# A change to a kernel

A Trainium2 kernel in Tile for eight cores. Each change is traced through the code before it is run; then its result is given, and at the end why.

## The inputs

From the reference program:

~~~python
kernel_name = 'mk_seq_postln_d1_jaxref_r8_ce12b5'
_drawn_inputs = setup_float32
def setup_float32(seed: int=0):
    np.random.seed(seed)
    _w = jnp.asarray
    def _L0_attn_setup():
        import jax, jax.numpy as jnp
        import numpy as np
        LN_EPS = 1e-05
        DENOM_EPS = 1e-06
        NUM_HEADS = 16
        def _layer_norm(x, gamma, beta):
            mu = jnp.mean(x, axis=-1, keepdims=True)
            var = jnp.mean(jnp.square(x - mu), axis=-1, keepdims=True)
            return (x - mu) * jax.lax.rsqrt(var + LN_EPS) * gamma + beta
        key = jax.random.key(0)
        k1, k2, k3 = jax.random.split(key, 3)
        B, L, D = (4, 512, 128)
        x = jax.random.normal(k1, (B, L, D), dtype=jnp.float32)
        gamma = jnp.ones((D,), dtype=jnp.float32)
        beta = jnp.zeros((D,), dtype=jnp.float32)
        Wqkv = jax.random.normal(k2, (D, 3 * D), dtype=jnp.float32) / np.sqrt(D)
        Wout = jax.random.normal(k3, (D, D), dtype=jnp.float32) / np.sqrt(D)
        return {'x': x, 'gamma': gamma, 'beta': beta, 'Wqkv': Wqkv, 'Wout': Wout}
    _L0_attn_in = _L0_attn_setup()
    def _L0_ffn_setup():
        import jax, jax.numpy as jnp
        import numpy as np
        B, S, D, E, F = (2, 256, 128, 14, 256)
        key = jax.random.key(0)
        k = jax.random.split(key, 4)
        h = jax.random.normal(k[0], (B, S, D), dtype=jnp.float32)
        router_w = jax.random.normal(k[1], (D, E), dtype=jnp.float32) * 0.02
        w1 = jax.random.uniform(k[2], (E, D, F), dtype=jnp.float32, minval=-1.0, maxval=1.0) * float(np.sqrt(6.0 / D))
        w2 = jax.random.uniform(k[3], (E, F, D), dtype=jnp.float32, minval=-1.0, maxval=1.0) * float(np.sqrt(6.0 / F))
        b1 = jnp.zeros((E, F), dtype=jnp.float32)
        b2 = jnp.zeros((E, D), dtype=jnp.float32)
        return {'h': h, 'router_w': router_w, 'w1': w1, 'b1': b1, 'w2': w2, 'b2': b2}
    _L0_ffn_in = _L0_ffn_setup()
    _d = {'L0_attn_x': _L0_attn_in['x'], 'L0_attn_gamma': _L0_attn_in['gamma'], 'L0_attn_beta': _L0_attn_in['beta'], 'L0_attn_Wqkv': _L0_attn_in['Wqkv'], 'L0_attn_Wout': _L0_attn_in['Wout'], 'L0_ffn_router_w': _L0_ffn_in['router_w'], 'L0_ffn_w1': _L0_ffn_in['w1'], 'L0_ffn_b1': _L0_ffn_in['b1'], 'L0_ffn_w2': _L0_ffn_in['w2'], 'L0_ffn_b2': _L0_ffn_in['b2']}
    _x0 = _d['L0_attn_x']
    _d['L0_attn_x'] = jax.random.normal(jax.random.fold_in(jax.random.key(0), 1), (2, 1024, 128), dtype=_x0.dtype)
    del _x0
    return _d
def setup_float32(seed=0):
    import zlib
    import numpy as np
    out = dict(_drawn_inputs(seed))
    spreads = {'L0_attn_gamma': (1.0, 0.6),
     'L0_attn_beta': (0.0, 0.1),
     'L0_ffn_b1': (0.0, 0.784),
     'L0_ffn_b2': (0.0, 0.769)}
    factors = {}
    for name, (base, spread) in spreads.items():
        noise = np.random.default_rng([zlib.crc32(name.encode()), seed]).standard_normal(out[name].shape)
        drawn = base * np.exp(spread * noise) if base else spread * noise
        out[name] = jnp.asarray(drawn.astype(out[name].dtype))
    for name, factor in factors.items():
        out[name] = (out[name] * factor).astype(out[name].dtype)
    return out
def setup_inputs():
    return {k: jnp.asarray(v).astype(jnp.bfloat16) for k, v in setup_float32(0).items()}
~~~

## The kernel

This version passes the check below.

~~~python
import numpy as np
from contextlib import ExitStack
from concourse import mybir, bass
from concourse.libnrt import logical_to_physical_core_id, get_dma_mask_from_physical, PhysicalAddress
ACT = mybir.ActivationFunctionType
ALU = mybir.AluOpType
X = mybir.AxisListType.X
bf = mybir.dt.bfloat16
f32 = mybir.dt.float32
E, F, D, H, HD = 14, 256, 128, 16, 8
L = D - 1
W = (11, 1, 1, 0, 0, 1, 0, 8, 2)
def input_shard_spec():
    return {"L0_attn_x": ("core_a", ("core_b", "hbm"), None)}
def kernel(tc, ins, outs):
    nc = tc.nc
    x = ins["L0_attn_x"][:, :, :]
    gamma = ins["L0_attn_gamma"][:]
    beta = ins["L0_attn_beta"][:]
    wqkv = ins["L0_attn_Wqkv"][:, :]
    wout = ins["L0_attn_Wout"][:, :]
    wr = ins["L0_ffn_router_w"][:, :]
    w1 = ins["L0_ffn_w1"][:, :, :]
    b1 = ins["L0_ffn_b1"][:, :]
    w2 = ins["L0_ffn_w2"][:, :, :]
    b2 = ins["L0_ffn_b2"][:, :]
    out = outs[0][:, :, :]
    stack = ExitStack()
    G = [list(range(8))]
    V, S, T, GP = nc.vector, nc.scalar, nc.tensor, nc.gpsimd
    with (
        tc.sbuf_pool(name="sb", bufs=1) as P,
        tc.sbuf_pool(name="hidp", bufs=12) as HP,
        tc.psum_pool(name="ps", bufs=1) as PS,
        tc.manual_schedule(),
    ):
        def sb(shape, dt, name):
            return P.tile(shape, dt, name=name)
        def bank(b, name, n=128, dt=f32):
            return PS.tile([128, n], dt, name=name, offset=2048 * b)
        xb = sb([128, 2, D], bf, "xb")
        wq_s = sb([128, 3 * D], bf, "wq_s")
        wg = sb([128, 3 * D], bf, "wg")
        gam = sb([128, 1], bf, "gam")
        bet = sb([128, 1], bf, "bet")
        wo_s = sb([128, D], bf, "wo_s")
        w1raw = sb([128, E, F], bf, "w1raw")
        w1p = sb([128, E, F], bf, "w1p")
        w2s = sb([128, E, 2, D], bf, "w2s")
        wr_s = sb([128, E], bf, "wr_s")
        b2_s = sb([128, D], bf, "b2_s")
        GP.memset(b2_s[:], 0.0)
        nc.sync.dma_start(out=xb[:, 0, :], in_=x[0, 0:128, :])
        nc.sync.dma_start(out=xb[:, 1, :], in_=x[0, 128:256, :])
        nc.sync.dma_start(out=wq_s[:], in_=wqkv)
        nc.sync.dma_start(out=gam[:], in_=gamma.unsqueeze(1), allow_slow_non_contiguous=True)
        nc.sync.dma_start(out=bet[:], in_=beta.unsqueeze(1), allow_slow_non_contiguous=True)
        S.preload_act_table_set("natural_log_exp_and_others")
        def load_w1(a, b):
            nc.sync.dma_start(out=w1raw[:, a:b, :], in_=w1[a:b].rearrange("e d f -> d e f"))
        load_w1(0, 4)
        load_w1(4, 8)
        nc.sync.dma_start(out=wo_s[:], in_=wout)
        nc.sync.dma_start(out=wr_s[:], in_=wr)
        load_w1(8, E)
        nc.sync.dma_start(out=w1p[L:D, :, :], in_=b1.unsqueeze(0))
        nc.sync.dma_start(out=b2_s[0:E, :], in_=b2)
        ident = sb([128, 128], bf, "ident")
        GP.memset(ident[:], 0.0)
        GP.affine_select(out=ident[:], in_=ident[:], compare_op=ALU.not_equal, fill=1.0, base=0,
                         pattern=[[-1, 128]], channel_multiplier=1)
        m16 = sb([128, H], f32, "m16")
        GP.memset(m16[:], 1.0)
        GP.affine_select(out=m16[:], in_=m16[:], compare_op=ALU.is_ge, fill=0.0, base=0,
                         pattern=[[-HD, H]], channel_multiplier=1)
        GP.affine_select(out=m16[:], in_=m16[:], compare_op=ALU.is_ge, fill=0.0, base=HD - 1,
                         pattern=[[HD, H]], channel_multiplier=-1)
        cm = sb([128, 128], bf, "cm")
        GP.affine_select(out=cm[:], in_=ident[:], compare_op=ALU.not_equal, fill=-1.0, base=-L,
                         pattern=[[0, 128]], channel_multiplier=1)
        GP.affine_select(out=cm[:], in_=cm[:], compare_op=ALU.not_equal, fill=0.0, base=-2 * L,
                         pattern=[[1, 128]], channel_multiplier=1)
        dmy = sb([128, 256], bf, "dmy")
        V.memset(dmy[:], 0.0)
        pd = bank(5, "pd", 256)
        def warm(n):
            for _ in range(n):
                T.matmul(pd[:], lhsT=dmy[:, 0:128], rhs=dmy[:], start=True, stop=True)
        ones = sb([1, 256], bf, "ones")
        V.memset(ones[:], 1.0)
        neg1 = sb([128, 1], f32, "neg1")
        V.memset(neg1[:], -1.0)
        epsln = sb([128, 1], f32, "epsln")
        V.memset(epsln[:], 1e-5)
        epsd = sb([128, 128], bf, "epsd")
        GP.memset(epsd[:], 0.0)
        left = np.float32(1e-6)
        for r in range(3):
            part = np.float32(np.asarray([left]).view(np.uint32)[0:1].__and__(np.uint32(0xFFFF0000)).view(np.float32)[0])
            GP.memset(epsd[32 * r:32 * r + 1, :], float(part))
            left = np.float32(left - part)
        onesd = sb([128, 256], bf, "onesd")
        GP.memset(onesd[:], 1.0)
        va = [sb([128, H, HD + 1], bf, f"va{j}") for j in range(2)]
        yT = [sb([128, 128], bf, f"yT{j}") for j in range(2)]
        for j in range(2):
            V.memset(va[j][:, :, HD:HD + 1], 1.0)
            V.memset(yT[j][96:128, :], 1.0)
        ident2 = sb([128, 128], bf, "ident2")
        V.tensor_scalar(out=ident2[:], in0=ident[:], scalar1=2.0, scalar2=None, op0=ALU.mult)
        vpid = V.partition_id()
        spid = nc.sync.partition_id()
        GP.tensor_tensor(out=wg[:], in0=wq_s[:], in1=gam[:].to_broadcast([128, 3 * D]), op=ALU.mult)
        pT = [bank(6 + j, f"pT{j}", 128, bf) for j in range(2)]
        pv = [bank(j, f"pv{j}") for j in range(2)]
        pk = [PS.tile([128, 2, D], f32, name=f"pk{j}", offset=2048 * (2 + j)) for j in range(2)]
        pq = bank(4, "pq", 256)
        for j in range(2):
            T.matmul(pk[j][:, 0, :], lhsT=ones[:, 0:128], rhs=ones[:, 0:128], start=True, stop=False)
        T.matmul(pq[:], lhsT=ones[:, 0:128], rhs=ones[:], start=True, stop=False)
        warm(W[0])
        st1 = sb([128, 2, 6], f32, "st1")
        mv1 = sb([128, 2, 2], f32, "mv1")
        rs1 = sb([128, 2], f32, "rs1")
        xc = [sb([128, D], bf, f"xc{j}") for j in range(2)]
        for j in range(2):
            V.bn_stats(out=st1[:, j, :], in_=xb[:, j, :])
            V.bn_aggr(out=mv1[:, j, :], in_=st1[:, j, :])
            S.activation(out=rs1[:, j:j + 1], in_=mv1[:, j, 1:2], func=ACT.Ln, bias=epsln[:])
            S.activation(out=rs1[:, j:j + 1], in_=rs1[:, j:j + 1], func=ACT.Exp, scale=-0.5)
        for j in range(2):
            V.tensor_scalar(out=xc[j][:], in0=xb[:, j, :], scalar1=mv1[:, j, 0:1], scalar2=None, op0=ALU.subtract)
        zed = sb([128, 1024], bf, "zed")
        gat = [nc.dram_tensor(f"gat{j}", [8, 128, 128], bf) for j in range(2)]
        pio = sb([128, 1], f32, "pio")
        nmh = sb([128, 2], bf, "nmh")
        nml = sb([128, 2], bf, "nml")
        nmd = sb([128, 2], f32, "nmd")
        woc = sb([128, D], bf, "woc")
        stw = sb([128, 6], f32, "stw")
        mvw = sb([128, 2], f32, "mvw")
        xh = [sb([128, D], bf, f"xh{j}") for j in range(2)]
        xnT = [sb([128, 128], bf, f"xnT{j}") for j in range(2)]
        def beta_mm(j, kv):
            p, c = (pv[j][:], 2 * D) if kv == "v" else (pk[j][:, 1 if kv == "k" else 0, :], D)
            T.matmul(p, lhsT=bet[:].to_broadcast([128, 128]), rhs=wq_s[:, c:c + D], start=(kv == "v"), stop=False)
        def x_mm(j, kv):
            p, c = (pv[j][:], 2 * D) if kv == "v" else (pk[j][:, 1 if kv == "k" else 0, :], D)
            T.matmul(p, lhsT=xnT[j][:], rhs=wg[:, c:c + D], start=False, stop=(kv != "k"))
        for j in range(2):
            V.tensor_scalar(out=xh[j][:], in0=xc[j][:], scalar1=rs1[:, j:j + 1], scalar2=None, op0=ALU.mult)
            T.transpose(pT[j][:], xh[j][:], ident[:])
            if j == 0:
                beta_mm(0, "k")
                beta_mm(0, "v")
        beta_mm(1, "k")
        for j in range(2):
            V.tensor_copy(xnT[j][:], pT[j][:])
        x_mm(0, "k")
        x_mm(0, "v")
        beta_mm(1, "v")
        x_mm(1, "k")
        beta_mm(0, "k1")
        x_mm(0, "k1")
        x_mm(1, "v")
        beta_mm(1, "k1")
        x_mm(1, "k1")
        T.matmul(pq[:], lhsT=wq_s[:, 0:D], rhs=bet[:].to_broadcast([128, 256]), start=False, stop=False)
        for j in range(2):
            T.matmul(pq[:, j * 128:(j + 1) * 128], lhsT=wg[:, 0:D], rhs=xnT[j][:], start=False, stop=(j == 1))
        pws = {}
        def center(h, b):
            pws[h] = bank(b, f"pw{h}", 512)
            T.matmul(pws[h][:], lhsT=cm[:], rhs=w1raw[:, 2 * h:2 * h + 2, :].rearrange("p e f -> p (e f)"), start=True, stop=True)
        def center_out(eng, h):
            o, i = w1p[0:L, 2 * h:2 * h + 2, :], pws[h][0:L, :].rearrange("p (e f) -> p e f", e=2)
            if eng is S:
                S.activation(out=o, in_=i, func=ACT.Copy)
            else:
                V.tensor_copy(o, i)
        ek = [sb([128, D], bf, f"ek{j}") for j in range(2)]
        ks = [sb([128, D], bf, f"ks{j}") for j in range(2)]
        def vh(j):
            return pv[j][:].rearrange("p (h e) -> p h e", h=H)
        for j in range(2):
            S.activation(out=ek[j][:], in_=pk[j][:, 1, :], func=ACT.Exp)
        S.activation(out=va[1][:, :, 0:HD], in_=vh(1), func=ACT.Copy)
        V.tensor_copy(va[0][:, :, 0:HD], vh(0))
        for j in range(2):
            V.scalar_tensor_tensor(out=ks[j][:], in0=ek[j][:], scalar=1.0, in1=pk[j][:, 0, :], op0=ALU.min, op1=ALU.max)
        center(0, 6)
        pkk = bank(2, "pkk", 36)
        for j in range(2):
            for g in range(4):
                T.matmul(pkk[32 * g:32 * g + 32, :], lhsT=ks[j][:, 32 * g:32 * g + 32], rhs=va[j][:, 4 * g:4 * g + 4, :],
                         start=(j == 0), stop=(j == 1))
        center(1, 7)
        center(2, 0)
        center(3, 1)
        kvc = sb([128, 36], bf, "kvc")
        V.bn_stats(out=stw[:], in_=wo_s[:])
        V.tensor_copy(kvc[:], pkk[:])
        kva = sb([128, 8, 4, 9], bf, "kva")
        with tc.collective(replica_groups=G, shared_outs=[kva[:]], sems=1) as cc:
            inc = cc.remote_dma_broadcast_einops(kva[:].rearrange("p r a e -> p r (a e)"), kvc[:],
                                                 remote_sem=cc.sems[0], repeat="R p f -> S p R f")
            cc.wait_inc(cc.sems[0], inc, acquire=[kva[:]])
        V.memset(w2s[0:1, :, 0, 0:1], 0.0)
        V.bn_aggr(out=mvw[:], in_=stw[:])
        nc.sync.dma_start(out=w2s[:, 0:7], in_=w2[0:7].rearrange("e (p c) d -> p e c d", c=2))
        GP.tensor_scalar(out=nmh[:], in0=mv1[:, :, 0], scalar1=-1.0, scalar2=None, op0=ALU.mult)
        GP.tensor_tensor(out=nmd[:], in0=mv1[:, :, 0], in1=nmh[:], op=ALU.add)
        GP.tensor_scalar(out=nml[:], in0=nmd[:], scalar1=-1.0, scalar2=None, op0=ALU.mult)
        GP.tensor_tensor(out=woc[:], in0=wo_s[:], in1=mvw[:, 0:1].to_broadcast([128, D]), op=ALU.subtract)
        GP.memset(zed[:], 0.0)
        GP.iota(pio[:], pattern=[[0, 1]], base=0, channel_multiplier=1, allow_small_or_imprecise_dtypes=True)
        iob = sb([128, E, 128], bf, "iob")
        GP.iota(iob[:], pattern=[[1, E], [0, 128]], base=0, channel_multiplier=0, allow_small_or_imprecise_dtypes=True)
        for j in range(2):
            nc.sync.dma_start(out=gat[j][:, :, :].flatten().rearrange("(p f) -> p f", p=128), in_=zed[:])
        nc.sync.dma_start(out=w2s[:, 7:14], in_=w2[7:14].rearrange("e (p c) d -> p e c d", c=2))
        eq = sb([128, 256], bf, "eq")
        qT = sb([128, 256], bf, "qT")
        S.activation(out=eq[:], in_=pq[:], func=ACT.Exp, bias=neg1[:])
        center_out(S, 0)
        V.scalar_tensor_tensor(out=qT[:], in0=eq[:], scalar=1.0, in1=pq[:], op0=ALU.min, op1=ALU.max)
        center_out(V, 1)
        center_out(S, 2)
        center_out(S, 3)
        pwr = bank(3, "pwr", E)
        T.matmul(pwr[:], lhsT=cm[:], rhs=wr_s[:], start=True, stop=True)
        center(4, 6)
        center_out(S, 4)
        center(5, 7)
        center(6, 2)
        wrh = sb([128, E], bf, "wrh")
        wrl = sb([128, E], bf, "wrl")
        pden = bank(4, "pden", 256)
        T.matmul(pden[:], lhsT=epsd[:], rhs=onesd[:], start=True, stop=False)
        kvs = sb([128, 4, 9], f32, "kvs")
        mine = kva[:, bass.ds((vpid // 4) * 4, 4)].rearrange("p r a e -> p a e r")
        ksbd = sb([128, 4, 4, HD], bf, "ksbd")
        kvbd = sb([128, 4, 4, HD], bf, "kvbd")
        m44 = m16[:].rearrange("p (g a) -> p g a", g=4).unsqueeze(3).to_broadcast([128, 4, 4, HD])
        V.tensor_reduce(out=kvs[:, :, HD:HD + 1], in_=mine[:, :, HD:HD + 1, :], axis=X, op=ALU.add)
        V.tensor_tensor(out=ksbd[:], in0=kvs[:, :, HD:HD + 1].unsqueeze(1).to_broadcast([128, 4, 4, HD]), in1=m44, op=ALU.mult)
        V.tensor_reduce(out=kvs[:, :, 0:HD], in_=mine[:, :, 0:HD, :], axis=X, op=ALU.add)
        V.tensor_copy(wrh[:], pwr[:])
        V.tensor_tensor(out=kvbd[:], in0=kvs[:, :, 0:HD].unsqueeze(1).to_broadcast([128, 4, 4, HD]), in1=m44, op=ALU.mult)
        T.matmul(pden[:], lhsT=ksbd[:].rearrange("p g a e -> p (g a e)"), rhs=qT[:], start=False, stop=True)
        center_out(V, 5)
        pr = [bank(j, f"pr{j}") for j in range(2)]
        for j in range(2):
            T.matmul(pr[j][:], lhsT=ident2[:], rhs=xb[:, j, :], start=True, stop=False)
            for nm in (nmh, nml):
                T.matmul(pr[j][:], lhsT=ident2[:], rhs=nm[:, j:j + 1].to_broadcast([128, D]), start=False, stop=False)
        pnum = bank(6, "pnum", 256)
        T.matmul(pnum[:], lhsT=kvbd[:].rearrange("p g a e -> p (g a e)"), rhs=qT[:], start=True, stop=True)
        warm(W[6])
        lden = sb([128, 256], f32, "lden")
        rden = sb([128, 256], f32, "rden")
        attT = sb([128, 256], bf, "attT")
        cj = [slice(0, 128), slice(128, 256)]
        st2 = sb([128, 6], f32, "st2")
        mv2 = sb([128, 2], f32, "mv2")
        rs2 = sb([128, 2], f32, "rs2")
        for j in range(2):
            S.activation(out=lden[:, cj[j]], in_=pden[:, cj[j]], func=ACT.Ln)
        for j in range(2):
            S.activation(out=rden[:, cj[j]], in_=lden[:, cj[j]], func=ACT.Exp, scale=-1.0)
        for j in range(2):
            V.tensor_tensor(out=attT[:, cj[j]], in0=pnum[:, cj[j]], in1=rden[:, cj[j]], op=ALU.mult)
            T.matmul(pr[j][:], lhsT=attT[:, cj[j]], rhs=woc[:], start=False, stop=True)
        center_out(S, 6)
        warm(W[7])
        ya = [sb([128, D], bf, f"ya{j}") for j in range(2)]
        pU = [bank(2 + 2 * j, f"pU{j}", 128, bf) for j in range(2)]
        ssq = sb([128, 1], f32, "ssq")
        sqj = sb([128, D], bf, "sqj")
        S.activation(out=sqj[:], in_=pr[0][:], func=ACT.Square, accum_out=ssq[:])
        S.activation(out=rs2[:, 0:1], in_=ssq[:], func=ACT.Ln, scale=1.0 / D, bias=epsln[:])
        S.activation(out=rs2[:, 0:1], in_=rs2[:, 0:1], func=ACT.Exp, scale=-0.5)
        V.bn_stats(out=st2[:], in_=pr[1][:])
        V.tensor_tensor(out=wrl[:], in0=pwr[:], in1=wrh[:], op=ALU.subtract)
        V.bn_aggr(out=mv2[:], in_=st2[:])
        S.activation(out=rs2[:, 1:2], in_=mv2[:, 1:2], func=ACT.Ln, bias=epsln[:])
        S.activation(out=rs2[:, 1:2], in_=rs2[:, 1:2], func=ACT.Exp, scale=-0.5)
        S.preload_act_table_set("gelu_and_others")
        def y_scale(j):
            V.tensor_tensor(out=ya[j][:], in0=pr[j][:], in1=rs2[:, j:j + 1].to_broadcast([128, 128]), op=ALU.mult)
            T.transpose(pU[j][:], ya[j][:], ident[:])
        def y_out(j):
            V.tensor_copy(yT[j][0:L, :], pU[j][0:L, :])
        plog = [bank(3 + 2 * j, f"plog{j}", E) for j in range(2)]
        mx8 = sb([128, 2, 8], f32, "mx8")
        ix8 = sb([128, 2, 8], mybir.dt.uint32, "ix8")
        ixb = sb([128, 2], bf, "ixb")
        lg = sb([128, 2, E], f32, "lg")
        th = sb([128, 2, E], f32, "th")
        dn = sb([128, 2, E + 1], f32, "dn")
        V.memset(dn[:, :, E:E + 1], -1.0 / E)
        pp = sb([128, 2], f32, "pp")
        ixT = sb([128, 256], bf, "ixT")
        ohT = [sb([128, 128], bf, f"ohT{j}") for j in range(2)]
        mk = sb([128, E, 256], bf, "mk")
        GR = [(0, 0, 2), (0, 2, 4), (0, 6, 4), (0, 10, 4), (1, 0, 4), (1, 4, 4), (1, 8, 4), (1, 12, 2)]
        SLOT = [6, 0, 6, 4, 0, 6, 4, 0]
        POOL = (1, 3)
        HALVES = (1, 3, 5, 6)
        NG = len(GR)
        phs, hids = {}, {}
        def logits(j):
            T.matmul(plog[j][:], lhsT=yT[j][:], rhs=wrh[:], start=True, stop=False)
            T.matmul(plog[j][:], lhsT=yT[j][:], rhs=wrl[:], start=False, stop=True)
        def up(g, k0=0, k1=4):
            j, a, n = GR[g]
            ph = phs[g] if k0 else PS.tile([128, 4, 2, 128], f32, name=f"ph{g}", offset=2048 * SLOT[g])
            for k in range(k0, min(n, k1)):
                for c in range(2):
                    T.matmul(ph[:, k, c, :], lhsT=w1p[:, a + k, c::2], rhs=yT[j][:],
                             start=(k % 2 == 0 and c == 0), stop=(k % 2 == 1 and c == 1))
            phs[g] = ph
        def max_idx(j):
            V.max_index(out=ix8[:, j, :], in_max=mx8[:, j, :], in_values=plog[j][:])
        def index_T(j):
            pix = bank(4 - 2 * j, f"pix{j}")
            T.matmul(pix[:], lhsT=ixb[:, j:j + 1].to_broadcast([128, 128]), rhs=ident[:], start=True, stop=True)
            return pix
        def gelu(g):
            j, a, n = GR[g]
            hid = HP.tile([128, 4, 2, 128], bf, name="hid", tag="hid")
            S.activation(out=hid[:, 0:n], in_=phs[g][:, 0:n], func=ACT.Gelu)
            hids[g] = hid
        def mask_tile(j, a, n):
            c = slice(128 * j, 128 * j + 128)
            V.tensor_tensor(out=mk[:, a:a + n, c], in0=ixT[:, c].unsqueeze(1).to_broadcast([128, n, 128]),
                            in1=iob[:, a:a + n, :], op=ALU.is_equal)
        def mask_both(a, b):
            for e in range(a, b):
                V.tensor_scalar(out=mk[:, e, :], in0=ixT[:], scalar1=float(e), scalar2=None, op0=ALU.is_equal)
        def mult(g):
            j, a, n = GR[g]
            eng, step = GP if g in POOL else V, 2 if g in HALVES else n
            hm = []
            for k in range(0, n, step):
                t = HP.tile([128, 4, 2, 128], bf, name="hm", tag="hm")
                eng.tensor_tensor(
                    out=t[:, 0:step], in0=hids[g][:, k:k + step],
                    in1=mk[:, a + k:a + k + step, 128 * j:128 * j + 128].unsqueeze(2).to_broadcast([128, step, 2, 128]), op=ALU.mult)
                hm += [t[:, i] for i in range(step)]
            return hm
        def down(g, hm, k0=0, k1=4):
            j, a, n = GR[g]
            for k in range(k0, min(n, k1)):
                for c in range(2):
                    T.matmul(po[j][:], lhsT=hm[k][:, c, :], rhs=w2s[:, a + k, c, :],
                             start=(g in (0, 4) and k == 0 and c == 0), stop=(g == 7 and k == 1 and c == 1))
        def onehot_T(j):
            GP.tensor_scalar(out=ohT[j][:], in0=ixT[:, 128 * j:128 * j + 128], scalar1=pio[:], scalar2=None, op0=ALU.is_equal)
        st3 = sb([128, 2, 6], f32, "st3")
        mv3 = sb([128, 2, 2], f32, "mv3")
        rs3 = sb([128, 2], f32, "rs3")
        ep3 = sb([128, 2], f32, "ep3")
        sd3 = sb([128, 2], f32, "sd3")
        res = [sb([128, D], bf, f"res{j}") for j in range(2)]
        yp = [sb([128, D], bf, f"yp{j}") for j in range(2)]
        def bias_mm(j):
            T.matmul(po[j][:], lhsT=ohT[j][:], rhs=b2_s[:], start=False, stop=False)
        def residual_mm(j):
            T.matmul(po[j][:], lhsT=ident[:], rhs=yp[j][:], start=False, stop=(j == 0))
        def final_scale(j):
            V.scalar_tensor_tensor(out=res[j][:], in0=po[j][:], scalar=mv3[:, j, 0:1],
                                   in1=rs3[:, j:j + 1].to_broadcast([128, 128]), op0=ALU.subtract, op1=ALU.mult)
        def gather(cc):
            for arm in tc.SwitchCoreId([mybir.EngineType.Pool], n=128):
                r = arm.logical % 8
                dst = logical_to_physical_core_id(arm.logical - r, arm.node_id_4)
                pa = PhysicalAddress.from_phys(dst, node_id=arm.node_id_4)
                if r != 0:
                    msk = get_dma_mask_from_physical(int(arm) % 128, dst)
                    for j in range(2):
                        cc.remote_dma(gat[j][r, :, :], res[j][:], remote_sem=cc.sems[j], pid=pa.pnc,
                                      routing_id=pa.rid, dma_engine_mask=msk)
                else:
                    tot = 0
                    for s in range(1, 8):
                        sp = logical_to_physical_core_id(arm.logical + s, arm.node_id_4)
                        tot += bin(get_dma_mask_from_physical(sp, dst)).count("1")
                    for j in range(2):
                        cc.wait_inc(cc.sems[j], tot, acquire=[gat[j][:, :, :]])
        cc = stack.enter_context(tc.collective(replica_groups=G, shared_outs=[gat[0][:, :, :], gat[1][:, :, :]], sems=2))
        cc.wait_entry_barrier(synchronizes=[gat[0][:, :, :], gat[1][:, :, :]])
        y_scale(0)
        warm(W[8])
        y_scale(1)
        y_out(0)
        y_out(1)
        logits(0)
        up(0)
        up(1, 0, 2)
        logits(1)
        up(1, 2, 4)
        gelu(0)
        gelu(1)
        def max_val(j):
            V.max(out=mx8[:, j, :], in_=plog[j][:])
        def diff(j):
            V.tensor_tensor(out=lg[:, j, :], in0=plog[j][:], in1=mx8[:, j, 0:1].to_broadcast([128, E]), op=ALU.subtract)
        def index_col(j):
            V.tensor_copy(ixb[:, j:j + 1], ix8[:, j, 0:1])
        max_val(0)
        max_idx(0)
        index_col(0)
        pix0 = index_T(0)
        max_val(1)
        diff(0)
        max_idx(1)
        V.tensor_copy(ixT[:, 0:128], pix0[:])
        index_col(1)
        diff(1)
        mask_tile(0, 0, 6)
        onehot_T(0)
        up(2)
        pix1 = index_T(1)
        V.tensor_copy(ixT[:, 128:256], pix1[:])
        up(3)
        gelu(2)
        S.activation(out=th[:], in_=lg[:], func=ACT.Tanh, scale=0.5)
        po = [bank(3, "po0"), bank(2, "po1")]
        hm0 = mult(0)
        hm1 = mult(1)
        up(4)
        down(0, hm0)
        mask_both(6, 10)
        gelu(3)
        up(5)
        V.tensor_scalar(out=dn[:, :, 0:E], in0=th[:], scalar1=-0.5, scalar2=0.5, op0=ALU.mult, op1=ALU.add)
        hm2 = mult(2)
        mask_both(10, 12)
        mask_tile(1, 0, 4)
        V.reciprocal(out=dn[:], in_=dn[:])
        mask_both(12, E)
        hm3 = mult(3)
        gelu(4)
        down(1, hm1, 0, 2)
        down(2, hm2)
        up(6)
        gelu(5)
        down(1, hm1, 2, 4)
        up(7)
        hm4 = mult(4)
        mask_tile(1, 4, 2)
        V.tensor_reduce(out=pp[:], in_=dn[:], axis=X, op=ALU.add)
        bias_mm(0)
        down(3, hm3, 0, 2)
        down(4, hm4)
        gelu(6)
        hm5 = mult(5)
        V.tensor_scalar(out=yp[0][:], in0=ya[0][:], scalar1=pp[:, 0:1], scalar2=None, op0=ALU.mult)
        gelu(7)
        S.preload_act_table_set("sqrt_and_others")
        hm6 = mult(6)
        hm7 = mult(7)
        GP.tensor_tensor(out=yp[1][:], in0=ya[1][:], in1=pp[:, 1:2].to_broadcast([128, 128]), op=ALU.mult)
        GP.tensor_tensor(out=ep3[:], in0=pp[:], in1=pp[:], op=ALU.mult)
        onehot_T(1)
        GP.tensor_scalar(out=ep3[:], in0=ep3[:], scalar1=1e-5, scalar2=None, op0=ALU.mult)
        down(5, hm5)
        down(3, hm3, 2, 4)
        residual_mm(0)
        residual_mm(1)
        down(6, hm6)
        bias_mm(1)
        down(7, hm7)
        def std3(j):
            V.bn_aggr(out=mv3[:, j, :], in_=st3[:, j, :])
            S.activation(out=sd3[:, j:j + 1], in_=mv3[:, j, 1:2], func=ACT.Sqrt, bias=ep3[:, j:j + 1])
        def rstd3(j):
            V.reciprocal(out=rs3[:, j:j + 1], in_=sd3[:, j:j + 1])
        V.bn_stats(out=st3[:, 0, :], in_=po[0][:])
        std3(0)
        V.bn_stats(out=st3[:, 1, :], in_=po[1][:])
        rstd3(0)
        std3(1)
        final_scale(0)
        rstd3(1)
        final_scale(1)
        gather(cc)
        ov = out.rearrange("b (s j q) d -> j (b s) (q d)", s=4, j=2)
        with tc.If(spid == 0):
            for j in range(2):
                nc.sync.dma_start(out=out[0, j * 128:(j + 1) * 128, :], in_=res[j][:])
            for j in range(2):
                nc.sync.dma_start(out=ov[j, 1:8], in_=gat[j][1:8, :, :].rearrange("r q d -> r (q d)"))
        stack.close()
~~~

## The check

Each version is built for the chip and then run in the instruction-level simulator with its race detector on. The run must end, and the outputs must be finite and agree with the reference within bounds. A version can fail by a data race, a semaphore race, a deadlock, NaN or inf, wrong values, a read of memory that it has not written, or a refusal by the build. The simulator fills memory that was never written with NaN and refuses most reads of bytes that still belong to an earlier tile. Tile gives a tile its slot at its first write; tiles of one tag take their slots in the order in which the code first writes them, while other ready work may be reordered; a deadlock over slots is found when the kernel is built. The race detector takes semaphore waits and drains, with what follows from them, as order. Queue order serves between TensorE's matmuls and transposes, except in the row-tile case below; on another engine it does not order a compute instruction's write after an earlier compute instruction's read, whatever the distance. It also counts as data races, when nothing orders them, two engines on one PSUM bank and 32-partition quadrant, reads included; two matmuls from different row tiles of one tiling mode into one bank and quadrant; and two Pool instructions in which different Q7 cores both read or both write the same 16 partitions, the cores being counted from each operand's start partition. A wait on an engine's compute instruction covers its earlier compute instructions. Most reads of SBUF or PSUM bytes last written under another tensor's name are refused, padding included.

## Change 1, to the kernel above

~~~diff
--- before.py
+++ after.py
@@ -111,14 +111,13 @@
         vpid = V.partition_id()
         spid = nc.sync.partition_id()
         GP.tensor_tensor(out=wg[:], in0=wq_s[:], in1=gam[:].to_broadcast([128, 3 * D]), op=ALU.mult)
+        warm(W[0])
         pT = [bank(6 + j, f"pT{j}", 128, bf) for j in range(2)]
         pv = [bank(j, f"pv{j}") for j in range(2)]
-        pk = [PS.tile([128, 2, D], f32, name=f"pk{j}", offset=2048 * (2 + j)) for j in range(2)]
-        pq = bank(4, "pq", 256)
-        for j in range(2):
-            T.matmul(pk[j][:, 0, :], lhsT=ones[:, 0:128], rhs=ones[:, 0:128], start=True, stop=False)
-        T.matmul(pq[:], lhsT=ones[:, 0:128], rhs=ones[:], start=True, stop=False)
-        warm(W[0])
+        pk1 = [bank(2 + j, f"pkp{j}") for j in range(2)]
+        pk = [bank(5 - j, f"pk{j}") for j in range(2)]
+        for j in range(2):
+            T.matmul(pk1[j][:], lhsT=ones[:, 0:128], rhs=ones[:, 0:128], start=True, stop=False)
         st1 = sb([128, 2, 6], f32, "st1")
         mv1 = sb([128, 2, 2], f32, "mv1")
         rs1 = sb([128, 2], f32, "rs1")
@@ -142,11 +141,11 @@
         xh = [sb([128, D], bf, f"xh{j}") for j in range(2)]
         xnT = [sb([128, 128], bf, f"xnT{j}") for j in range(2)]
         def beta_mm(j, kv):
-            p, c = (pv[j][:], 2 * D) if kv == "v" else (pk[j][:, 1 if kv == "k" else 0, :], D)
-            T.matmul(p, lhsT=bet[:].to_broadcast([128, 128]), rhs=wq_s[:, c:c + D], start=(kv == "v"), stop=False)
+            p, c = (pv[j][:], 2 * D) if kv == "v" else ((pk if kv == "k" else pk1)[j][:], D)
+            T.matmul(p, lhsT=bet[:].to_broadcast([128, 128]), rhs=wq_s[:, c:c + D], start=(kv != "k1"), stop=False)
         def x_mm(j, kv):
-            p, c = (pv[j][:], 2 * D) if kv == "v" else (pk[j][:, 1 if kv == "k" else 0, :], D)
-            T.matmul(p, lhsT=xnT[j][:], rhs=wg[:, c:c + D], start=False, stop=(kv != "k"))
+            p, c = (pv[j][:], 2 * D) if kv == "v" else ((pk if kv == "k" else pk1)[j][:], D)
+            T.matmul(p, lhsT=xnT[j][:], rhs=wg[:, c:c + D], start=False, stop=True)
         for j in range(2):
             V.tensor_scalar(out=xh[j][:], in0=xc[j][:], scalar1=rs1[:, j:j + 1], scalar2=None, op0=ALU.mult)
             T.transpose(pT[j][:], xh[j][:], ident[:])
@@ -165,6 +164,8 @@
         x_mm(1, "v")
         beta_mm(1, "k1")
         x_mm(1, "k1")
+        pq = bank(6, "pq", 256)
+        T.matmul(pq[:], lhsT=ones[:, 0:128], rhs=ones[:], start=True, stop=False)
         T.matmul(pq[:], lhsT=wq_s[:, 0:D], rhs=bet[:].to_broadcast([128, 256]), start=False, stop=False)
         for j in range(2):
             T.matmul(pq[:, j * 128:(j + 1) * 128], lhsT=wg[:, 0:D], rhs=xnT[j][:], start=False, stop=(j == 1))
@@ -183,12 +184,12 @@
         def vh(j):
             return pv[j][:].rearrange("p (h e) -> p h e", h=H)
         for j in range(2):
-            S.activation(out=ek[j][:], in_=pk[j][:, 1, :], func=ACT.Exp)
+            S.activation(out=ek[j][:], in_=pk[j][:], func=ACT.Exp)
         S.activation(out=va[1][:, :, 0:HD], in_=vh(1), func=ACT.Copy)
         V.tensor_copy(va[0][:, :, 0:HD], vh(0))
         for j in range(2):
-            V.scalar_tensor_tensor(out=ks[j][:], in0=ek[j][:], scalar=1.0, in1=pk[j][:, 0, :], op0=ALU.min, op1=ALU.max)
-        center(0, 6)
+            V.scalar_tensor_tensor(out=ks[j][:], in0=ek[j][:], scalar=1.0, in1=pk1[j][:], op0=ALU.min, op1=ALU.max)
+        center(0, 4)
         pkk = bank(2, "pkk", 36)
         for j in range(2):
             for g in range(4):
@@ -231,12 +232,12 @@
         T.matmul(pwr[:], lhsT=cm[:], rhs=wr_s[:], start=True, stop=True)
         center(4, 6)
         center_out(S, 4)
+        pden = bank(4, "pden", 256)
+        T.matmul(pden[:], lhsT=epsd[:], rhs=onesd[:], start=True, stop=False)
         center(5, 7)
         center(6, 2)
         wrh = sb([128, E], bf, "wrh")
         wrl = sb([128, E], bf, "wrl")
-        pden = bank(4, "pden", 256)
-        T.matmul(pden[:], lhsT=epsd[:], rhs=onesd[:], start=True, stop=False)
         kvs = sb([128, 4, 9], f32, "kvs")
         mine = kva[:, bass.ds((vpid // 4) * 4, 4)].rearrange("p r a e -> p a e r")
         ksbd = sb([128, 4, 4, HD], bf, "ksbd")
~~~

### Trace

**Step 1. Hunks in order.**
- Hunk 1: `warm(W[0])` moves ahead of the seeds. `pk1` is new, on banks 2 and 3 (names pkp0, pkp1). `pk` moves to `bank(5 - j, ...)`, banks 5 and 4. The early `pq` on bank 4 and its seed go. The seeds now write `pk1[j]`.
- Hunk 2: `beta_mm` and `x_mm` choose between `pk` and `pk1`. Start is now `kv != "k1"` and stop is always True in `x_mm`.
- Hunk 3: `pq` is made on bank 6 and seeded after the k1 matmuls.
- Hunk 4: Exp reads `pk[j]`, max reads `pk1[j]`, and `center(0, 6)` becomes `center(0, 4)`.
- Hunk 5: `pden` (bank 4) and its first matmul move ahead of `center(5, 7)`.

**Step 2. Accumulation values on the split banks.** pkp0 gets the seed with start=True (ones times ones over K=1, so 1), then `beta_mm(0,"k1")` with start=False, then `x_mm(0,"k1")` with start=False, stop=True. The sum is 1 + k. pk0 gets `beta_mm(0,"k")` with start=True, then `x_mm(0,"k")`, and holds k. `ek` = exp(k), and `min(ek,1)` against 1+k gives the same feature as before. The Trainium skill's PSUM page says `first_mm` clears a whole bank on the quadrants written. pk and pk1 sit in four separate banks (5, 4, 2, 3), so no start clears another group's bits. Values are right for j=0 and for j=1.

**Step 3. Does pq on bank 6 meet pT0?** pT0 is written by `T.transpose(pT[0]...)` and read by `V.tensor_copy(xnT[0][:], pT[0][:])`. The new pq seed is traced after both, and pT0 has no later use. The x matmuls ahead of the seed read `xnT[0]`, so TensorE has already had to wait for that copy. pq gets the seed with start=True, the beta matmul over 256 columns, then two halves, one per j: 1 + q as before. The readers are `eq` on ScalarE and `qT` on VectorE. `center(4, 6)` is traced after `qT`, so pq has ended by then. This place holds.

**Step 4. Does pw0 on bank 4 meet pk1's tile?** The tile named pk1 (`pk[1]`, bank 4) is last read by the j=1 Exp, traced before `center(0, 4)`. pw0 is read by `center_out(S, 0)`, traced before the moved pden. The pden matmul comes after `center_out(S, 4)` in the text, hence after pw0's last reader. Then pden is read by the two Ln calls, and pU1 takes bank 4 later. Every tile on bank 4 ends before the next starts.

**Step 5. Banks 2 and 3.** pkp0's last reader is the j=0 `scalar_tensor_tensor`, and `pkk` on bank 2 follows it. pkp1's is the j=1 one, and `pwr` on bank 3 follows. The operands are one PSUM input plus one SBUF input on VectorE, which is legal. Nothing is wrong here.

**Step 6. Bank 5: who else lives there?** `pd = bank(5, "pd", 256)` is one tile, made once, and `warm` writes it each time: `T.matmul(pd[:], lhsT=dmy[:, 0:128], rhs=dmy[:], start=True, stop=True)`. The calls use W = (11, 1, 1, 0, 0, 1, 0, 8, 2):
- `warm(W[0])`: 11 matmuls, now before the seeds.
- `warm(W[6])`: 0.
- `warm(W[7])`: 8, after `center_out(S, 6)`.
- `warm(W[8])`: 2, between `y_scale(0)` and `y_scale(1)`.

So pd's last accessor is the second matmul of `warm(W[8])`, far down the kernel. Before the change, the next tile on bank 5 is plog1 (`bank(3 + 2 * j)` at j=1), first written in `logits(1)`, after `warm(W[8])`. The lifetimes were disjoint.

Now `pk[0]` = `bank(5 - 0, "pk0")`, bytes 10240 to 10752 of each partition. pd covers 10240 to 11264. pk0 is first written by `beta_mm(0, "k")`, inside the xh loop, after 11 warm matmuls and before the other ten.

**Step 7. Can pk0 take bytes that pd still owns?** Tile gives each tile a release that depends on all of its accessors, and a tile takes its space at its first write. pd's release thus depends on the ten later warm matmuls. The first of them is placed after pk0's on TensorE, under `tc.manual_schedule()`, which by its name keeps the written order. pk0's first matmul needs pd's release, and that release needs matmuls behind pk0's in the TensorE order. Those matmuls cannot be brought forward past pk0's write, nor does any line end pd early or make a second pd tile for `W[7]` and `W[8]`. That is a cycle, not merely a delay.

**Step 8. Could the overlap instead be tolerated?** If explicit offsets were taken only as addresses, with dependencies tracked by bytes, the late warm matmuls would overwrite pk0's bank after the Exp has read it. pd is never read, so no value would suffer. plog1 starts its own group with start=True. The result would then be right, and ordering would need only the Exp before `warm(W[7])`: TensorE at that point waits on `attT`, which follows from the Exp through ks and the rest. The outcome rests on how the builder handles offset tiles. Release by tile is the stated rule, and every other offset reuse in the kernel is between tiles whose lifetimes do not interleave: ph3 at offset 4 (banks 4 and 5) comes after plog1's last reader, and po1 on bank 2 after pix1. Nothing in the printed code shows interleaving to be allowed.

**Step 9. Remaining checks.** SBUF does not grow. PSUM tiles are within one bank each: 512 bytes for pk and pk1, 1024 for pq and pden. Moving pden's first matmul does not mix groups: `ksbd` joins bank 4 with start=False, and no other start hits bank 4 between them, as `center(5, 7)` and `center(6, 2)` use banks 7 and 2. The kva semaphores are unchanged.

**Step 10. Weighing.** Arithmetic, flags and the reuse on banks 2, 3, 4 and 6 hold. The one fault is pk0 placed inside the life of pd on bank 5. By Tile's release rule, pk0's first write waits for warm matmuls that stand behind it in the same queue, and the build should find that cycle before any run. The forecast is a deadlock over space, with the remaining doubt being whether offset tiles escape the release rule.

Verdict before the run: it deadlocks (chance of passing: 17 in 100).

### Result

The version deadlocked.

~~~text
concourse.bass_interp.DeadlockException: Deadlock detected!
Tile pk0_192 (needed by I-225, InstMatmult from kernel.py::145) is waiting for a slot of tag 'offset=10240 bytes=2048 bufs=1 align_bytes=32' of pool 'ps' (bufs=1); all of that tag's slots are held by pd_146.
If the tiles on a line above must be live at the same time, raise bufs= for their tag or give some of them another tag.
If tiles on the same bytes must be live at the same time, give one of them other bytes, for example with offset= or a larger ring window.
Core 0, ins I-226, InstMatmult from kernel.py::145 deadlocked waiting for instruction I-225, InstMatmult from kernel.py::145 to start in instruction I-226
Core 0, ins I-228, InstMatmult from kernel.py::151 deadlocked waiting for instruction I-226, InstMatmult from kernel.py::145 to start in instruction I-228
Core 0, ins I-229, InstMatmult from kernel.py::145 deadlocked waiting for instruction I-228, InstMatmult from kernel.py::151 to start in instruction I-229
Core 0, ins I-231, InstTensorCopy from kernel.py::157 deadlocked waiting for instruction I-228, InstMatmult from kernel.py::151 to complete in instruction I-231
Core 0, ins I-232, InstMatmult from kernel.py::148 deadlocked waiting for instruction I-225, InstMatmult from kernel.py::145 to start in instruction I-232
Core 0, ins I-232, InstMatmult from kernel.py::148 deadlocked waiting for instruction I-229, InstMatmult from kernel.py::145 to start in instruction I-232
Core 0, ins I-233, InstMatmult from kernel.py::148 deadlocked waiting for instruction I-232, InstMatmult from kernel.py::148 to start in instruction I-233
Core 0, ins I-234, InstMatmult from kernel.py::145 deadlocked waiting for instruction I-233, InstMatmult from kernel.py::148 to start in instruction I-234
Core 0, ins I-235, InstMatmult from kernel.py::148 deadlocked waiting for instruction I-231, InstTensorCopy from kernels/t
~~~

## Trying a fix

Step 7 found this: `pk0_192`, needed by I-225 (line 145, `beta_mm`), waits for the slot at offset 10240 held by `pd_146`, whose later warm matmuls stand behind it. A separate tile for `warm(W[6])` onward ends `pd` after `warm(W[0])` and keeps the bank split.

~~~diff
--- before.py
+++ after.py
@@ -258,4 +258,5 @@
         pnum = bank(6, "pnum", 256)
         T.matmul(pnum[:], lhsT=kvbd[:].rearrange("p g a e -> p (g a e)"), rhs=qT[:], start=True, stop=True)
+        pd = bank(5, "pd2", 256)
         warm(W[6])
         lden = sb([128, 256], f32, "lden")
~~~

`warm` looks up `pd` at each call, so the eleven early matmuls use the first tile, and the eight and two later ones use `pd2`. Bank 5 then passes from pd to pk0, pd2 and plog1 with disjoint lives; pk0's Exp is written far ahead of pd2. No bytes are added. The remaining risk is a race or another slot wait on banks 4 or 6 that the build stop hid; steps 3 and 4 speak against it. Chance of passing: 90 in 100.

The patched version passed the check.

The run confirms that giving the warm matmuls from `warm(W[6])` on a tile of their own removes the slot deadlock, and that no second fault was hidden behind it. The patched version was not run on a chip. The patch cures the fault for the check and keeps the whole bank split. Its new wait, for pk0's Exp before `warm(W[7])`, was already implied by the earlier matmul that reads `attT`.

## Why change 1 failed

The rule that decides the case is Tile's: a tile is released only after all its accessors, and a tile placed by offset must wait for that release too. The message shows the wait and the holder; that the freeing matmuls stand behind the waiting one is read from the code. Before the change nothing else used bank 5 until plog1, first written in `logits(1)`, after `warm(W[8])`.

On a chip. The build stops while the instructions are being ordered, so no program exists and nothing reaches a chip.

The trace in hindsight. The forecast was right. Steps 6 and 7 decided it, and their counts of 11, 8 and 2 and the byte offsets hold.

Step 8's doubt, whether offset tiles escape the release rule, is settled: they do not.

To carry over. When a PSUM tile is moved to a fixed bank, list every later call that still reads or writes the tile already there, helper calls such as `warm` included. A use of the old tile that must come after the newcomer's first write, such as one behind it in the fixed order of the same engine, is a slot deadlock.
